# A change to a kernel

A Trainium2 kernel in raw Bass. Each change is traced through the code before it is run; then its result is given, and at the end why.

## The inputs

The reference program's inputs, by name, type and shape:

~~~text
L0_attn_hidden_states: float32 [2, 1024, 256]
L0_attn_Wq: float32 [256, 256]
L0_attn_Wk: float32 [256, 256]
L0_attn_Wv: float32 [256, 256]
L0_attn_Wo: float32 [256, 256]
L0_attn_splat_positions: float32 [16, 8, 16]
L0_attn_splat_directions: float32 [16, 8, 16]
L0_attn_splat_log_scales: float32 [16, 8]
L0_attn_splat_log_amplitudes: float32 [16, 8]
L0_attn_directional_strength: float32 []
L0_attn_position_sensitivity: float32 []
L0_attn_gsa_strength: float32 []
L0_ffn_gate_w: float32 [256, 768]
L0_ffn_up_w: float32 [256, 768]
L0_ffn_down_w: float32 [768, 256]
L0_ffn_gate_scale: float32 [768]
L0_ffn_up_scale: float32 [768]
L0_ffn_down_scale: float32 [256]
L1_attn_memory: float32 [256, 128]
L1_attn_Wq: float32 [1024, 256]
L1_attn_Wk: float32 [1024, 128]
L1_attn_Wv: float32 [1024, 128]
L1_attn_Wo: float32 [256, 1024]
L1_attn_log_beta: float32 [8]
L1_attn_g_state: float32 [256]
L1_attn_b_state: float32 [256]
L1_attn_g_mem: float32 [128]
L1_attn_b_mem: float32 [128]
L1_ffn_ln1_w: float32 [256]
L1_ffn_ln2_w: float32 [256]
L1_ffn_kv_d_w: float32 [256, 64]
L1_ffn_q_d_w: float32 [256, 64]
L1_ffn_k_u_w: float32 [64, 128]
L1_ffn_v_u_w: float32 [64, 256]
L1_ffn_q_u_w: float32 [64, 128]
L1_ffn_rope_k_w: float32 [256, 128]
L1_ffn_rope_q_w: float32 [64, 128]
L1_ffn_o_w: float32 [256, 256]
L1_ffn_sh_gate: float32 [256, 128]
L1_ffn_sh_up: float32 [256, 128]
L1_ffn_sh_down: float32 [128, 256]
L1_ffn_r_gate: float32 [7, 256, 128]
L1_ffn_r_up: float32 [7, 256, 128]
L1_ffn_r_down: float32 [7, 128, 256]
L1_ffn_router_w: float32 [256, 7]
L1_ffn_router_b: float32 [7]
~~~

## The kernel

This version passes the check below. Parts that the changes do not touch are left out, as marked.

~~~python
from collections import deque
from contextlib import ExitStack, contextmanager
from itertools import islice
import numpy as np
import concourse.bass as bass
from concourse import mybir
F32 = mybir.dt.float32
F32R = mybir.dt.float32r
BF16 = mybir.dt.bfloat16
U32 = mybir.dt.uint32
ALU = mybir.AluOpType
ACT = mybir.ActivationFunctionType
X_AXIS = mybir.AxisListType.X
P = 128
B, S, D = 2, 1024, 256
T = B * S
NT = T // P
DC = D // P
# ... lines 19 to 33 left out
class Kernel:
    def __init__(self, nc, ctx, ins, out):
        self.nc, self.ctx, self.ins, self.out = nc, ctx, ins, out
# ... lines 37 to 52 left out
    def sems(self, names):
        return [self.sem(n) for n in names.split()]
    def sb(self, name, shape, dt=F32):
        self.n += 1
        return self.scopes[-1].enter_context(self.nc.sbuf_tensor(f"{name}_{self.n}", shape, dt))
# ... lines 58 to 73 left out
class Stage:
# ... lines 75 to 83 left out
    def sp(self, e):
        pass
# ... lines 86 to 123 left out
        by = k.mask_by[:].rearrange("p a s n -> p (a s) n")
# ... lines 125 to 153 left out
class FirstNorm(Stage):
# ... lines 155 to 160 left out
            self.xn = [k.sb("xn", [P, D]) for _ in range(2)]
            self.pt = [k.ps("pt", [P, DC, P]) for _ in range(2)]
# ... lines 163 to 167 left out
    def sp(self, e):
        k = self.k
        e.dma_start(k.x[:, 0:NT // 2], k.ins["x_a"]).then_inc(self.x_loaded, 16)
        e.dma_start(k.x[:, NT // 2:], k.ins["x_b"]).then_inc(self.x_loaded, 16)
        e.dma_start(self.wv[:], k.ins["wv0"]).then_inc(self.wv_loaded, 16)
        for n, (tile, name) in enumerate(zip(self.rounding.raw, ("gate_w", "up_w", "down_w"))):
            e.dma_start(tile[:], k.ins[name]).then_inc(self.rounding.loaded, 16)
            if n == 0:
                for weight, source in self.rest.weights():
                    e.dma_start(weight[:], k.ins[source]).then_inc(self.rest.loaded, 16)
        w = self.rounding
        for tile, name in ((w.gs, "gate_s"), (w.us, "up_s"), (w.dsc, "down_s")):
            e.dma_start(tile[:], k.ins[name]).then_inc(w.scales_loaded, 16)
# ... lines 181 to 242 left out
class QueriesAndKeys(Stage):
# ... lines 244 to 270 left out
    def sp(self, e):
        k = self.k
        for n in range(self.ROUNDS):
            i, s = n // 2, n % 2
            scratch, cols = (k.rec_q, k.rec_k)[s], slice((i % 2) * 512, (i % 2) * 512 + 512)
            for c in range(DC):
                e.wait_ge(self.lo_made, 2 * n + c + 1)
                for r, t in ((0, self.hi), (HD, self.lo)):
                    h0 = (i // 2) * H + c * 8
                    e.dma_start(scratch[h0:h0 + 8, r:r + HD, cols], f32(t[s][c][:])).then_inc(self.sent[2 * s + c], 16)
            e.wait_ge(self.f_steps, 6 * (n + 1))
            for r in range(4):
                h0 = (i // 2) * H
                e.dma_start(scratch[h0:h0 + H, 2 * HD + r * NS:2 * HD + (r + 1) * NS, cols],
                            f32(self.fs[s][r][:])).then_inc(self.f_sent[s], 16)
# ... lines 286 to 429 left out
        self.gs, self.us, self.dsc = k.sb("gs", [P, FC]), k.sb("us", [P, FC]), k.sb("dsc", [P, D])
        self.loaded, self.scales_loaded, self.steps = k.sems("loaded scales_loaded steps")
# ... lines 432 to 468 left out
class SwiGLU(Stage):
# ... lines 470 to 479 left out
            self.py = [k.ps("py", [P, D]) for _ in range(2)]
# ... lines 481 to 485 left out
        self.gate_in, self.up_in, self.silu_made, self.fused, self.fh_made, self.fl_made, self.down_in, self.scaled, self.added = k.sems(
            "gate_in up_in silu_made fused fh_made fl_made down_in scaled added")
# ... lines 488 to 521 left out
    def sp(self, e):
        self.first.send(e)
# ... lines 524 to 577 left out
    def pool(self, e):
        k = self.k
        for n in range(NT):
# ... lines 581 to 583 left out
            e.tensor_tensor(k.x[:, n, :], k.x[:, n, :], self.y[n % 2][:], ALU.add).then_inc(self.added, 1)
class Together(Stage):
# ... lines 586 to 599 left out
    def sp(self, e):
        for part in self.parts:
            part.sp(e)
# ... lines 603 to 605 left out
class AttentionOperands:
    def __init__(self, k, kinds, scope, early):
# ... lines 608 to 617 left out
        self.loaded = [k.sem("loaded") for _ in range(3)]
# ... lines 619 to 629 left out
    def load(self, k, e, g):
        p = g % 3
        for w, (_, tile, at, first) in enumerate(self.of):
            u, q, keys = self.head(g, w), self.qs[p][:, tile, :], self.ks[p][:, tile, :]
            for t, r, src, n in ((q, 0, k.rec_q, 32), (q, 32, k.rec_q, 16), (keys, 0, k.rec_k, 16), (keys, 16, k.rec_k, 32)):
                e.dma_start(f32(t[at + r:at + r + n, :]), src[u, first:first + n, :]).then_inc(self.loaded[p], 16)
class AttentionStart(Stage):
# ... lines 637 to 645 left out
    def sp(self, e):
        t = self.t
        self.records.wait_stored(e)
        for p in range(t.early):
            e.wait_ge(self.made, 2 * (p + 1))
            t.load(self.k, e, p)
# ... lines 652 to 684 left out
class FirstMaxima:
    def __init__(self, k):
# ... lines 687 to 689 left out
        self.x_in, self.x_read, self.steps, self.whole, self.sent = k.sems("x_in x_read steps whole sent")
        self.px = None
    def product(self, e, n):
        if n:
            e.wait_ge(self.x_read, n)
        else:
            e.wait_ge(self.ops.loaded[0], 16 * self.ops.PARTS)
# ... lines 697 to 704 left out
    def row(self, e):
# ... lines 706 to 709 left out
        e.tensor_tensor(most[:, 0, 3::-2, :], most[:, 0, 3::-2, :], most[:, 0, 0:3:2, :],
                        ALU.subtract).then_inc(self.whole, 1)
# ... lines 712 to 730 left out
class Attention(Stage):
# ... lines 732 to 734 left out
    def __init__(self, k, operands, t, records, begun=None):
        self.k, self.ops, self.t, self.records = k, operands, t, records
        self.begun, self.before = begun, 0 if begun is None else 1
        self.order = self.ORDERS[operands.nk]
        self.vals, self.heads = k.vals, k.heads
        (self.x_in, self.x_read, self.max_whole, self.max_steps, self.row_sent, self.scored, self.exp_made, self.cut,
         self.summed, self.po_read, self.rec_steps, self.head_out) = k.sems(
            "x_in x_read max_whole max_steps row_sent scored exp_made cut summed po_read rec_steps head_out")
        self.place_made = k.sem("place_made")
        self.loaded = operands.loaded
# ... lines 745 to 765 left out
    def schedule(self):
        groups, n = self.ops.groups, len(self.blocks)
        if self.begun is None:
# ... lines 769 to 771 left out
        for g in range(groups):
            ahead = self.maxima(g + 1) if g + 1 < groups else iter(())
# ... lines 774 to 777 left out
            for what in self.order if g else self.first():
# ... lines 779 to 781 left out
                elif what == "m":
                    yield from islice(ahead, 1)
# ... lines 784 to 821 left out
    def sp(self, e):
        k, tl, t = self.k, self.ops, self.t
        for what, g, _, _ in self.units:
            if what == "load":
                if g < 3:
                    e.wait_ge(self.place_made, 2 * (g + 1 - tl.early))
                else:
                    e.wait_ge(self.scored, 48 * (g - 2))
                if g == tl.groups // B:
                    self.records.wait_stored(e)
                tl.load(k, e, g)
# ... lines 833 to 838 stand in the diff
            e.wait_ge(self.begun.sent, 16)
        e.wait_ge(self.row_sent, 16 * (tl.groups - self.before))
    def places(self, g, what, arg):
        at = self.units.index((what, g, None, arg))
        return sum(u[0] in ("max", "rows", "turn") for u in self.units[:at + 1])
    def pe(self, e):
        k, tl, ops = self.k, self.t, self.ops
        places, scores, maxed, std_place = 0, 0, -1, {}
        for what, g, w, arg in self.units:
# ... lines 848 to 851 left out
            if what == "max":
                if g > maxed:
                    e.wait_ge(self.loaded[p], 16 * ops.PARTS * (g // 3 + 1))
# ... lines 855 to 868 left out
            elif what == "scores":
# ... lines 870 to 873 left out
                if scores % 48 == 0:
                    if g or self.begun is None:
                        e.wait_ge(self.row_sent, 16 * (g + 1 - self.before))
                    else:
                        e.wait_ge(self.begun.sent, 16)
# ... lines 879 to 881 left out
                e.matmul(tl.pss[scores % 3][:, 512 - width:512], ops.ks[p][at:at + STACK + 1, tile, j * P:(j + 1) * P],
                         ops.qs[p][at:at + STACK + 1, tile, q1 - width:q1], start=fresh, stop=True,
                         skip_group_check=not fresh).then_inc(self.scored, 1)
# ... lines 885 to 906 left out
    def act(self, e):
        tl, n = self.t, len(self.blocks)
        scores = 0
        for what, g, w, arg in self.units:
            if what == "scores":
                width, _ = self.width(arg)
                e.wait_ge(self.scored, scores + 1)
# ... lines 914 to 923 left out
    def dve(self, e):
        tl = self.t
        places, turns, rec, most_steps = 0, 0, Steps(self.rec_steps), Steps(self.max_steps)
        for what, g, w, arg in self.units:
# ... lines 928 to 933 left out
            elif what == "rows":
# ... lines 935 to 937 left out
                if self.ops.nk == 2:
                    most_steps(least)
                    e.wait_ge(self.max_steps, most_steps.n)
                    e.tensor_tensor(most[:, 0, 3::-2, :], most[:, 0, 3::-2, :], most[:, 0, 0:3:2, :],
                                    ALU.subtract).then_inc(self.max_whole, 1)
# ... lines 943 to 990 left out
class OutputAndMemory(Stage):
    def __init__(self, k):
# ... lines 993 to 999 stand in the diff
            self.wq, self.wo = (k.sb(n, [P, HH, D]) for n in ("wq", "wo"))
            self.wk, self.wv = (k.sb(n, [P, HH, P]) for n in ("wk", "wv"))
# ... lines 1002 to 1005 left out
            self.pk, self.pv = k.ps("pk", [P, NM]), k.ps("pv", [P, NM])
            self.pa = [[k.ps("pa", [P, 2, D]) for _ in range(3)]]
# ... lines 1008 to 1026 stand in the diff
            e.wait_ge(self.o_made, t + 1)
            if t >= 3:
                e.wait_ge(self.added, t - 2)
            for c in range(DC):
                x = e.transpose(self.py[t % 3][:, 0, c * P:(c + 1) * P], self.o[t % 4][:, c * P:(c + 1) * P], k.ident[:])
            x.then_inc(self.turned, 1)
        def keys(h):
            if h:
                e.wait_ge(self.kt_made, h)
# ... lines 1036 to 1042 stand in the diff
                turn(t + 1)
            e.wait_ge(self.ot_made, t + 1)
            products(e, self.py[t % 3][:, 1], [(self.ot[t % 4][:, c, :], self.w[:, c, :])
                                               for c in range(DC)]).then_inc(self.y_in, 1)
        e.wait_ge(self.mem_normed, MC)
# ... lines 1048 to 1050 left out
        e.wait_ge(self.loaded, 128)
        e.wait_ge(self.mt_made, 1)
        e.wait_ge(self.added, NT)
# ... lines 1054 to 1068 left out
    def act(self, e):
        k = self.k
        for t in range(NT):
            if t == 12:
                e.wait_ge(self.mem_var, 1)
                half_root(k, e, self.mm.var).then_inc(self.mem_root, 1)
                e.wait_ge(self.loaded, 128)
                e.activation(self.beta[:], self.beta[:], ACT.Exp).then_inc(self.beta_made, 1)
            e.wait_ge(self.turned, t + 1)
            if t >= 4:
                e.wait_ge(self.y_in, t - 3)
            e.activation(self.ot[t % 4][:], self.py[t % 3][:, 0].rearrange("p (c q) -> p c q", c=DC),
                         ACT.Copy).then_inc(self.ot_made, 1)
        e.wait_ge(self.beta_halved, 1)
# ... lines 1083 to 1098 left out
        half_root(k, e, k.hop_scale).then_inc(self.h_roots, 1)
        half_root(k, e, k.rms).then_inc(self.h_roots, 1)
    def dve(self, e):
        k = self.k
        mem, of_x, of_h = Steps(self.mem_steps), Steps(self.x_steps), Steps(self.h_steps)
        for t in range(NT):
            if t == 8:
                e.wait_ge(self.loaded, 128)
                self.mm.start(e, self.mem, mem, range(MC))
                self.mm.finish(e, mem, self.mem_var)
            if t == 14:
                e.wait_ge(self.mem_root, 1)
                mem(e.reciprocal(self.mm.var[:], self.mm.var[:]))
                e.wait_ge(self.beta_made, 1)
                e.tensor_scalar(self.beta[:], self.beta[:], 0.5, None, ALU.mult).then_inc(self.beta_halved, 1)
                e.wait_ge(self.mem_steps, mem.n)
                for m in range(MC):
                    e.tensor_scalar(self.mn[:, m, :], self.mem[:, m, :], self.mm.mean[:, m:m + 1], self.mm.var[:, m:m + 1],
                                    ALU.subtract, ALU.mult).then_inc(self.mem_normed, 1)
            e.wait_ge(self.y_in, t + 1)
            e.tensor_tensor(k.x[:, t, :], k.x[:, t, :], self.py[t % 3][:, 1], ALU.add).then_inc(self.added, 1)
            if t:
                e.wait_ge(self.added, t)
# ... lines 1122 to 1124 left out
        e.wait_ge(self.added, NT)
# ... lines 1126 to 1137 left out
        for h in range(HH):
            for t in (2 * h, 2 * h + 1):
                e.tensor_scalar(k.h[:, t, :], k.x[:, t, :], self.mx.mean[:, t:t + 1], self.mx.var[:, t:t + 1],
                                ALU.subtract, ALU.mult).then_inc(self.h_made, 1)
# ... lines 1142 to 1149 left out
        of_h(e.tensor_copy(k.hop_mean[:], mean[:]))
        of_h(e.tensor_tensor(mean[:], mean[:], mean[:], ALU.mult))
        of_h(e.tensor_copy(k.hop_scale[:], var[:]))
        e.wait_ge(self.h_steps, of_h.n)
        e.tensor_tensor(k.rms[:], mean[:], var[:], ALU.add).then_inc(self.h_squares, 1)
        for n, root in enumerate((k.hop_scale, k.rms)):
            e.wait_ge(self.h_roots, n + 1)
            of_h(e.reciprocal(root[:], root[:]))
    def pool(self, e):
        for t in range(NT):
            if t >= 4:
                e.wait_ge(self.turned, t - 3)
            e.tensor_copy(self.o[t % 4][:].rearrange("p (h d) -> p h d", h=H),
                          self.heads[:, t // QT * H:(t // QT + 1) * H, t % QT, :]).then_inc(self.o_made, 1)
class Hopfield(Stage):
# ... lines 1165 to 1173 left out
                 26: [(22, 0), (22, 1)], 27: [(23, 0)]}
    def __init__(self, k):
        self.k = k
# ... lines 1177 to 1183 stand in the diff
            self.sw = [k.sb("sw", [P, 2, HH, NM]) for _ in range(self.CHAINS + 1)]
            self.ra, self.rp = [k.sb("ra", [P, NM, 2]) for _ in range(7)], [k.sb("rp", [P, NM, 2]) for _ in range(6)]
            self.top = [k.sb("top", [P, 16, 8]) for _ in chains]
# ... lines 1187 to 1190 left out
            self.tau = [k.sb("tau", [P, 16]) for _ in range(3)]
            self.m2, self.root, self.rec = ([k.sb(n, [P, w, 16]) for w in (1, 2)] for n in "m2 root rec".split())
            self.inv, self.w, self.y = (k.sb(n, [P, 2, 16]) for n in "inv w y".split())
# ... lines 1194 to 1203 stand in the diff
            "least_made first_made joint_made first_asked joint_asked first_root joint_root move_made next_move_made")
        self.summed, self.spread_made, self.pool_steps = k.sems("summed spread_made pool_steps")
    def tile(self, g, i):
        return 2 * (g % 4 + 4 * (g // 12)) + i
# ... lines 1208 to 1233 left out
        return [[] for _ in range(self.PAIRS + 1)]
    def view(self, g, q):
# ... lines 1236 to 1245 stand in the diff
        def turn(g, q):
            n = 8 * g + q
            e.wait_ge(self.cut_made, n + 1)
            if n >= 2:
                e.wait_ge(self.wt_made, n - 1)
            if q < 2 and self.begins(g + 4):
                e.wait_ge(self.xt_made, self.tile(g + 4, q) + 1)
            for h in range(2):
                for c in range(2):
                    x = e.transpose(self.pt[n % 2][:, 2 * h + c, :], self.view(g, q)[:, h, c * P:(c + 1) * P], k.ident[:])
            x.then_inc(self.turned, 1)
        def scores(g, i, half):
            n, step = 4 * g + 2 * i + half, g // 4 % 3
            if n >= 2:
                e.wait_ge(self.s_made, n - 1)
            if step:
                e.wait_ge(self.wt_made, 8 * (g - 4) + 4 * i + 2 * half + 2)
            else:
                e.wait_ge(self.xt_made, 2 * (g % 4 + 4 * (g // 12)) + i + 1)
            rhs = k.again if step else k.to_scores
            for h in range(4):
                for c in range(2):
                    lhsT = self.turned_view(g - 4, i, 4 * half + h, c) if step else self.xt[g % 4][:, i, c, :]
                    x = e.matmul(self.pss[n % 2][:, h, :], lhsT, rhs[:, 4 * half + h, c, :], start=c == 0, stop=c == 1)
            x.then_inc(self.scored, 1)
        def result(g, i, h):
# ... lines 1272 to 1276 left out
                x = e.matmul(self.pz[i][:], self.turned_view(g, i, h, c), k.to_out[:, h, c, :],
                             start=(h, c) == (0, 0), stop=(h, c) == (HH - 1, 1))
            if h == HH - 1:
# ... lines 1280 to 1286 stand in the diff
                e.wait_ge(self.wt_made, 8 * (g - 4))
            for c in range(DC):
                x = e.transpose(self.pt[i][:, c, :], self.xn[n % 2][:, c * P:(c + 1) * P], k.ident[:])
            x.then_inc(self.state_in, 1)
        for i in range(2):
            state(0, i)
        for beat in range(-1, self.n + 3):
            results, q = self.results(beat), 0
            for what in self.PE_ORDER:
# ... lines 1296 to 1304 left out
                elif what == "x":
                    if self.begins(beat + 2):
                        for i in range(2):
                            state(beat + 2, i)
                elif beat + 1 < self.n:
                    scores(beat + 1, *divmod("abcd".index(what), 2))
    def act(self, e):
        e.drain()
        ra = 0
        def relus(g, r, q, n):
            self.wait_negated(e, g, r)
            if n >= 7:
                e.wait_ge(self.ra_read, n - 6)
# ... lines 1318 to 1320 left out
            x.then_inc(self.ra_made, 1)
# ... lines 1322 to 1328 left out
        def square(g, q):
            n = 8 * g + q
            e.wait_ge(self.turned, n + 1)
            e.activation(self.view(g, q).rearrange("p h n -> p (h n)"), self.pt[n % 2][:].rearrange("p a t -> p (a t)"),
                         ACT.Square).then_inc(self.wt_made, 1)
        def scores(g, i, half):
            n = 4 * g + 2 * i + half
            e.wait_ge(self.scored, n + 1)
            if self.ends(g - 5):
                e.wait_ge(self.y_in, self.tile(g - 5, i) + 1)
            e.activation(self.sw[g % 5][:, i, 4 * half:4 * half + 4, :], self.pss[n % 2][:], ACT.Copy).then_inc(self.s_made, 1)
        def cut(g, q):
# ... lines 1341 to 1344 left out
            x.then_inc(self.cut_made, 1)
# ... lines 1346 to 1372 left out
    def pool(self, e):
        e.drain()
        k = self.k
        e.memset(self.carry[:], 1.0).then_inc(self.consts, 1)
        for n in range(8):
            e.memset(self.share[:, n:n + 1], -1.0 / (n + 1)).then_inc(self.consts, 1)
            e.memset(self.spread[:, n:n + 1], (n + 1) ** -0.5).then_inc(self.consts, 1)
        e.wait_ge(self.consts, 17)
        e.memset(self.carry[:].rearrange("p (h n) -> p h n", n=8)[:, :, 0], 0.0).then_inc(self.consts, 1)
        rp, taus = 0, 0
        def state(g):
            for i in range(2):
                n = self.tile(g, i)
                if n >= 2:
                    e.wait_ge(self.state_in, n - 1)
                e.tensor_scalar(self.xn[n % 2][:], k.h[:, n, :], k.hop_mean[:, n:n + 1], k.hop_scale[:, n:n + 1],
                                ALU.subtract, ALU.mult).then_inc(self.xn_made, 1)
        def most(g, r):
            nonlocal rp, taus
            self.wait_negated(e, g, r)
            e.tensor_scalar(self.tau[r][:], self.negated(g, r), -1.0, 0.0, ALU.mult, ALU.add).then_inc(self.tau_made, 1)
# ... lines 1394 to 1398 left out
            e.wait_ge(self.tau_made, taus)
            for q in range(self.BY_ACT, self.PAIRS):
                if rp >= 6:
                    e.wait_ge(self.rp_read, rp - 5)
# ... lines 1403 to 1405 left out
                x.then_inc(self.rp_made, 1)
                rp += 1
        def spread(g):
            e.wait_ge(self.summed, g + 1)
            e.tensor_tensor(self.sums[:], self.sums[:], self.share[:].unsqueeze(1).to_broadcast([P, 16, 8]),
                            ALU.mult).then_inc(self.pool_steps, 1)
# ... lines 1412 to 1418 stand in the diff
                most(rounds[2], 2)
            if 1 <= beat <= self.n:
                spread(beat - 1)
            if 1 in rounds:
                most(rounds[1], 1)
            if self.begins(beat + 1):
                state(beat + 1)
            if 0 in rounds:
                most(rounds[0], 0)
    def start(self, e, g):
        e.wait_ge(self.top_made, 16 * (g + 1))
# ... lines 1430 to 1435 left out
    def first_step(self, e, g, step, read_a, read_p):
# ... lines 1437 to 1441 left out
        e.wait_ge(self.ra_read, read_a)
        e.wait_ge(self.rp_read, read_p)
# ... lines 1444 to 1455 left out
        at = step(e.tensor_tensor(root, z, root, ALU.subtract))
# ... lines 1457 to 1462 left out
    def joint_step(self, e, beat, step, read_a, read_p):
# ... lines 1464 to 1472 left out
        e.wait_ge(self.ra_read, read_a)
        e.wait_ge(self.rp_read, read_p)
# ... lines 1475 to 1489 left out
        at = step(e.tensor_tensor(y, z_old, z, ALU.subtract))
# ... lines 1491 to 1521 left out
    def dve(self, e):
        e.drain()
# ... lines 1524 to 1530 stand in the diff
                pass
        def moments(g, r, between):
            st = self.st[(g + 1 + r) % 2][:, r]
            pool, act = range(self.BY_ACT, self.PAIRS), range(self.BY_ACT)
            for q in [*pool, *act] if r != 1 else [*act, *pool]:
                if q < self.BY_ACT:
                    e.wait_ge(self.ra_made, self.bn_a + 1)
                    e.bn_stats(st[:, q, :], self.ra[self.bn_a % 7][:].rearrange("p n h -> p (n h)")).then_inc(self.ra_read, 1)
                    self.bn_a += 1
                else:
                    e.wait_ge(self.rp_made, self.bn_p + 1)
                    e.bn_stats(st[:, q, :], self.rp[self.bn_p % 6][:].rearrange("p n h -> p (n h)")).then_inc(self.rp_read, 1)
# ... lines 1543 to 1546 left out
        def largest(g, i, half, between):
            n = 4 * g + 2 * i + half
            e.wait_ge(self.s_made, n + 1)
            for h in range(4 * half, 4 * half + 4):
                e.max(self.top[g % 4][:, 8 * i + h, :], self.sw[g % 5][:, i, h, :]).then_inc(self.top_made, 1)
                next(between, None)
        def state(g, i):
            n = self.tile(g, i)
            e.wait_ge(self.state_in, n + 1)
# ... lines 1556 to 1563 stand in the diff
            e.wait_ge(self.y_in, n + 1)
            e.tensor_tensor(k.x[:, n, :], k.x[:, n, :], self.pz[i][:], ALU.add).then_inc(self.y_out, 1)
        for i in range(2):
            state(0, i)
        late = iter(())
        for beat in self.beats():
# ... lines 1570 to 1583 left out
            if w is not None:
                largest(w, 0, 0, joint)
            if self.begins(beat + 1):
                for i in range(2):
                    state(beat + 1, i)
            if w is not None:
# ... lines 1590 to 1596 left out
            if w is not None:
# ... lines 1598 to 1601 left out
class LatentProjections(Stage):
    PARTS = ((0, 0), (1, 0), (0, 1), (1, 1))
    stores_go_on = True
    def __init__(self, k, operands, place):
# ... lines 1606 to 1610 left out
        with k.scope():
# ... lines 1612 to 1615 left out
            self.xn = [k.sb("xn", [P, D]) for _ in range(8)]
# ... lines 1617 to 1619 left out
            self.pt = [k.ps("pt", [P, DC, P]) for _ in range(2)]
# ... lines 1621 to 1623 left out
        (self.ln_loaded, self.wd_loaded, self.w_loaded, self.rope_loaded, self.hi_made, self.lo_made, self.xn_by_dve,
         self.xn_by_act, self.turned, self.xh_made, self.xl_made, self.vals_clear, self.cleared, self.down, self.dh_made,
         self.dl_made, self.a_in, self.b_in, self.ta_made, self.tb_made, self.summed, self.th_made, self.tl_made,
         self.v_in, self.v_out) = k.sems(
            "ln_loaded wd_loaded w_loaded rope_loaded hi_made lo_made xn_by_dve xn_by_act turned xh_made xl_made vals_clear "
# ... lines 1629 to 1632 left out
    def sp(self, e):
        k, ops = self.k, self.operands
        e.dma_start(self.ln1[:], k.ins["ln1_w"]).then_inc(self.ln_loaded, 16)
        for n, src, _ in self.names:
            e.dma_start(self.raw[n][:], k.ins[src]).then_inc(self.wd_loaded if n == "wd" else self.w_loaded, 16)
        for tile, src in ((self.cos, "rope_cos"), (self.sin, "rope_sin")):
            e.dma_start(tile[:], k.ins[src][:, 0:S]).then_inc(self.rope_loaded, 16)
        for i in range(NB):
            for n, (s, c) in enumerate(self.PARTS):
                scratch, h0 = (k.rec_q, k.rec_k)[s], (i // 2) * H + c * 8
                e.wait_ge(self.tl_made, 4 * i + n + 1)
                for r, t in ((0, self.th), (HD, self.tl)):
                    e.dma_start(scratch[h0:h0 + 8, r:r + HD, (i % 2) * 512:(i % 2) * 512 + 512],
                                f32(t[n])).then_inc(self.sent[n], 16)
            if i == 1:
                for n in range(4):
                    e.wait_ge(self.sent[n], 64)
                e.wait_ge(self.cleared, 2)
                ops.load(k, e, 0)
        for g in range(1, ops.early):
            e.wait_ge(self.cleared, 2 * (g + 1))
            ops.load(k, e, g)
# ... lines 1655 to 1657 left out
    def pe(self, e):
        k, hi, lo = self.k, self.hi, self.lo
        def turn(t):
# ... lines 1661 to 1668 left out
            x.then_inc(self.turned, 1)
# ... lines 1670 to 1722 left out
    def act(self, e):
        k = self.k
        def high(t):
            i, ts = t // 4, slice(t % 4 * P, (t % 4 + 1) * P)
            e.wait_ge(self.turned, t + 1)
# ... lines 1728 to 1732 left out
        def norm(t):
            if t >= 8:
                e.wait_ge(self.turned, t - 7)
            e.activation(self.xn[t % 8][:], k.h[:, t, :], ACT.Copy, scale=k.rms[:, t:t + 1]).then_inc(self.xn_by_act, 1)
# ... lines 1737 to 1760 left out
        e.wait_ge(self.w_loaded, 16 * (len(self.names) - 1))
# ... lines 1762 to 1787 left out
    def dve(self, e):
        k = self.k
        def low(t):
            i, ts = t // 4, slice(t % 4 * P, (t % 4 + 1) * P)
            e.wait_ge(self.xh_made, DC * (t + 1))
            for c in range(DC):
                e.scalar_tensor_tensor(self.xl[i % 2][:, c, ts], self.pt[t % 2][:, c, :], self.ln1[:, c:c + 1],
                                       f32(self.xh[i % 2][:, c, ts]), ALU.mult, ALU.subtract).then_inc(self.xl_made, 1)
        def latents(i):
            e.wait_ge(self.dh_made, i + 1)
            e.tensor_tensor(self.dl[i % 2][:], self.pd[:], f32(self.dh[i % 2][:]), ALU.subtract).then_inc(self.dl_made, 1)
        def turned(i, n):
# ... lines 1800 to 1807 left out
        def rest(i, n):
            m = 4 * i + n
            e.wait_ge(self.th_made, m + 1)
            e.scalar_tensor_tensor(self.tl[n], self.ta[m % 2][:], 1.0 if self.PARTS[n][0] else HD ** -0.5,
                                   f32(self.th[n]), ALU.mult, ALU.subtract).then_inc(self.tl_made, 1)
        for t in range(4):
            e.tensor_scalar(self.xn[t][:], k.h[:, t, :], k.rms[:, t:t + 1], None, ALU.mult).then_inc(self.xn_by_dve, 1)
# ... lines 1815 to 1817 left out
        for m, (n, _, _) in enumerate(self.names):
            e.wait_ge(self.hi_made, m + 1)
            e.tensor_tensor(self.lo[n][:], self.raw[n][:], f32(self.hi[n][:]), ALU.subtract).then_inc(self.lo_made, 1)
# ... lines 1821 to 1860 left out
class OutputAndExperts(Stage):
    TURN, LOGITS = 9, 11
    def __init__(self, k):
# ... lines 1864 to 1866 left out
        with k.scope():
# ... lines 1868 to 1874 left out
            self.xn = [k.sb("xn", [P, D]) for _ in range(8)]
# ... lines 1876 to 1883 left out
            with k.scope():
# ... lines 1885 to 1887 left out
                self.pt = [k.ps("pt", [P, DC, P]) for _ in range(2)]
# ... lines 1889 to 1891 left out
            self.py = [k.ps("py", [P, D]) for _ in range(4)]
        (self.wo_loaded, self.small_loaded, self.loaded, self.dw_loaded, self.o_made, self.o_turned, self.ot_made,
         self.o_in, self.added, self.stats, self.var_made, self.squares, self.root_made, self.rms_made, self.xn_made,
         self.turned, self.xh_made, self.xl_made, self.xs_made, self.logits_in, self.logits_out, self.hi_made,
         self.lo_made, self.steps, self.sig_made, self.gate_in, self.up_in, self.silu_made, self.fused, self.h_added,
         self.y_in, self.y_read, self.dh_made, self.dl_made, self.zh_made, self.zl_made, self.shared) = k.sems(
            "wo_loaded small_loaded loaded dw_loaded o_made o_turned ot_made o_in added stats var_made squares root_made "
            "rms_made xn_made turned xh_made xl_made xs_made logits_in logits_out hi_made lo_made steps sig_made gate_in "
            "up_in silu_made fused h_added y_in y_read dh_made dl_made zh_made zl_made shared")
    def sp(self, e):
        k = self.k
        e.dma_start(self.wo[:], k.ins["lat_o"]).then_inc(self.wo_loaded, 16)
        for tile, name in ((self.ln2, "ln2_w"), (self.rb, "router_b"), (self.rw, "router_w")):
            e.dma_start(tile[:], k.ins[name]).then_inc(self.small_loaded, 16)
        for tile, name in ((self.g, "moe_gate"), (self.u, "moe_up")):
            e.dma_start(tile[:], k.ins[name]).then_inc(self.loaded, 16)
        e.dma_start(self.dw[:], k.ins["moe_down"]).then_inc(self.dw_loaded, 16)
    def steps_before(self):
        return range(NT + self.LOGITS)
    def pe(self, e):
        k = self.k
        def turn(t):
            e.wait_ge(self.o_made, t + 1)
            if t >= 4:
                e.wait_ge(self.added, t - 3)
# ... lines 1917 to 1923 stand in the diff
            t = u
            if t + 2 < NT:
# ... lines 1926 to 1931 stand in the diff
            if 0 <= t < NT:
                e.wait_ge(self.xn_made, t + 1)
                if t >= 2:
                    e.wait_ge(self.xl_made, DC * (t - 1))
                for c in range(DC):
                    x = e.transpose(self.pt[t % 2][:, c, :], self.xn[t % 8][:, c * P:(c + 1) * P], k.ident[:])
                x.then_inc(self.turned, 1)
# ... lines 1939 to 1947 left out
        e.wait_ge(self.added, NT)
        e.wait_ge(self.xl_made, DC * NT)
        e.wait_ge(self.logits_out, NT)
        def down(m):
# ... lines 1952 to 1956 left out
            for t in range(4):
# ... lines 1958 to 1960 left out
                products(e, self.py[t][:], [(zh[:, ts], self.dh[:, n, :]), (zh[:, ts], self.dl[:, n, :]),
                                            (zl[:, ts], self.dh[:, n, :])]).then_inc(self.y_in, 1)
# ... lines 1963 to 1979 left out
    def act(self, e):
        k = self.k
        for u in self.steps_before():
            t = u
            if t < NT:
# ... lines 1985 to 1987 left out
                e.activation(self.ot[t % 4][:], self.po[t % 4][:, 0].rearrange("p (c q) -> p c q", c=DC),
                             ACT.Copy).then_inc(self.ot_made, 1)
# ... lines 1990 to 1993 left out
            if 0 <= b < NT // 4 and u % 4 == 3:
                e.wait_ge(self.rms_made, b + 1)
                for t in range(4 * b, 4 * b + 4):
                    if t >= 8:
                        e.wait_ge(self.turned, t - 7)
                    e.activation(self.xn[t % 8][:], k.h[:, t, :], ACT.Copy, scale=k.rms[:, t:t + 1]).then_inc(self.xn_made, 1)
            t = u - self.TURN
            if 0 <= t < NT:
                if t == 0:
                    e.wait_ge(self.small_loaded, 48)
                e.wait_ge(self.turned, t + 1)
                for c in range(DC):
                    e.activation(self.xh[:, c, t * P:(t + 1) * P], self.pt[t % 2][:, c, :], ACT.Copy,
                                 scale=self.ln2[:, c:c + 1]).then_inc(self.xh_made, 1)
            if u == 5 or u == 8:
                e.wait_ge(self.loaded, 32)
# ... lines 2010 to 2016 left out
        for m in range(NB * NE):
# ... lines 2018 to 2023 left out
            if m >= 3:
                e.wait_ge(self.y_in, 4 * (m - 2))
# ... lines 2026 to 2059 left out
    def dve(self, e):
# ... lines 2061 to 2066 left out
        for u in self.steps_before():
            t = u
            if t < NT:
                e.wait_ge(self.o_in, t + 1)
                e.tensor_tensor(k.h[:, t, :], k.h[:, t, :], self.po[t % 4][:, 1], ALU.add).then_inc(self.added, 1)
            t = u - 1
            if 0 <= t < NT:
                e.wait_ge(self.added, t + 1)
# ... lines 2075 to 2086 left out
            if 0 <= t < NT:
                e.wait_ge(self.xh_made, DC * (t + 1))
                for c in range(DC):
                    e.scalar_tensor_tensor(self.xl[:, c, t * P:(t + 1) * P], self.pt[t % 2][:, c, :], self.ln2[:, c:c + 1],
                                           f32(self.xh[:, c, t * P:(t + 1) * P]), ALU.mult,
                                           ALU.subtract).then_inc(self.xl_made, 1)
# ... lines 2093 to 2099 left out
        def down(m):
            i, n = m // NE, m % NE
            for t in range(4):
                u = 4 * i + t
                col = self.wts[:, u, n - 1:n] if n else self.total[:, u:u + 1]
                e.wait_ge(self.y_in, 4 * m + t + 1)
# ... lines 2106 to 2131 left out
    def pool(self, e):
        k = self.k
        for t in range(NT):
            e.tensor_copy(self.o[t][:].rearrange("p (h d) -> p h d", h=H),
                          self.heads[:, t // QT * H:(t // QT + 1) * H, t % QT, :]).then_inc(self.o_made, 1)
        for m, (lo, raw, hi) in enumerate(((self.gl, self.g, self.gh), (self.ul, self.u, self.uh))):
            e.wait_ge(self.hi_made, m + 1)
            for n in range(NE):
                w = slice(n * P, (n + 1) * P)
                e.tensor_tensor(lo[:, :, w], raw[:, :, w], f32(hi[:, :, w]), ALU.subtract).then_inc(self.lo_made, 1)
# ... lines 2142 to 2147 left out
        def low(m):
            e.wait_ge(self.zh_made, m + 1)
            if m >= 3:
                e.wait_ge(self.y_in, 4 * (m - 2))
            e.tensor_tensor(self.zl[m % 3][:], self.hz[m % 3][:], f32(self.zh[m % 3][:]), ALU.subtract).then_inc(self.zl_made, 1)
        def add(t):
            e.tensor_tensor(k.x[:, t, :], k.x[:, t, :], k.h[:, t, :], ALU.add).then_inc(self.h_added, 1)
        def low_down(n):
            e.tensor_tensor(self.dl[:, n, :], self.dw[:, n, :], f32(self.dh[:, n, :]), ALU.subtract).then_inc(self.dl_made, 1)
# ... lines 2157 to 2159 left out
        e.wait_ge(self.added, NT)
# ... lines 2161 to 2174 left out
class Store(Stage):
    def __init__(self, k):
        self.k, self.stored = k, k.sem("stored")
    def sp(self, e):
# ... lines 2179 to 2188 stand in the diff
    k.hop_mean, k.hop_scale, k.rms = k.sb("hop_mean", [P, NT]), k.sb("hop_scale", [P, NT]), k.sb("rms", [P, NT])
    out = [Constants(k)]
    with ExitStack() as kept:
        with k.scope():
            k.blend = k.sb("blend", [P, 4, 4])
            opening = FirstMaxima(k)
            with ExitStack() as held:
                with k.scope():
# ... lines 2197 to 2201 left out
                        out += [FirstNorm(k, rest, weights), rest]
                    operands = AttentionOperands(k, ["std", "gsa"], held, 2)
                    opening.ops = operands
# ... lines 2205 to 2210 stand in the diff
            k.again, k.to_out = (k.sb_right(kept, n, [P, HH, 2, NM], F32) for n in ("again", "to_out"))
            through = k.used()
            last = OutputAndMemory(k)
# ... lines 2214 to 2228 left out
def two_layer_kernel(nc, ins, out):
    with ExitStack() as ctx:
        k = Kernel(nc, ctx, ins, out)
# ... lines 2232 to 2253 left out
        def sync(e):
            for n, stage in enumerate(todo):
                if stage.stores_go_on:
                    e.sem_inc(k.stage_end, 1)
                stage.sp(e)
# ... lines 2259 to 2266 left out
def layout(a):
# ... lines 2268 to 2278 left out
    o["wv0"], o["wo0"] = rows(f["L0_attn_Wv"].T), rows(f["L0_attn_Wo"].T)
    pos, dirs = f["L0_attn_splat_positions"], f["L0_attn_splat_directions"]
    for name, t in (("splat_pos", pos), ("splat_dir", dirs), ("neg_half", None)):
        m = np.zeros((D, H * NS), np.float32)
        for h in range(H):
            m[h * HD:(h + 1) * HD, h * NS:(h + 1) * NS] = -0.5 if t is None else t[h].T
# ... lines 2285 to 2333 left out
def kernel(**inputs):
# ... lines 2335 to 2338 left out
    ins = {n: nc.dram_tensor("in_" + n, a.shape, mybir.dt.from_np(a.dtype), kind="ExternalInput").ap()
# ... lines 2340 to 2344 left out
~~~

## The check

Each version is built for the chip and then run in the instruction-level simulator with its race detector on. The run must end, and the outputs must be finite and agree with the reference within bounds. A version can fail by a data race, a semaphore race, a deadlock, NaN or inf, wrong values, a read of memory that it has not written, or a refusal by the build. The simulator fills memory that was never written with NaN and refuses most reads of bytes that still belong to an earlier tile.

## Change 1, to the kernel above

~~~diff
--- before.py
+++ after.py
@@ -833,6 +833,8 @@
             elif what == "rows":
                 e.wait_ge(self.x_read, self.places(g, "rows", None))
                 e.dma_start(rows_of(tl, g), f32(t.rows[g % 2][:])).then_inc(self.row_sent, 16)
+        if self.begun is not None:
+            e.dma_start(k.ahead[:], k.ins["wo0"]).then_inc(k.ahead_loaded, 16)
         for p in range(3):
             e.wait_ge(self.loaded[p], 16 * tl.PARTS * len(range(p, tl.groups, 3)))
         if self.begun is not None:
@@ -993,7 +995,7 @@
         self.k = k
         self.heads = k.heads
         with k.scope():
-            self.w = k.sb("w", [P, DC, D])
+            self.w = k.ahead
             self.o = [k.sb("o", [P, D]) for _ in range(4)]
             self.ot = [k.sb("ot", [P, DC, P]) for _ in range(4)]
             self.mem = k.sb("mem", [P, MC, P])
@@ -1008,19 +1010,21 @@
             with k.scope():
                 self.py = [k.ps("py", [P, 2, D]) for _ in range(3)]
             self.pa.append([k.ps("pa", [P, 2, D]) for _ in range(3)])
-        (self.w_loaded, self.loaded, self.o_made, self.turned, self.ot_made, self.y_in, self.added, self.mem_steps,
+        (self.loaded, self.o_made, self.turned, self.ot_made, self.y_in, self.added, self.mem_steps,
          self.mem_var, self.mem_root, self.beta_made, self.beta_halved, self.mem_normed, self.mem_turned, self.mt_made,
          self.k_in, self.kt_made, self.vt_made, self.folded, self.a_out, self.c_out, self.x_steps, self.x_var,
          self.x_root, self.h_made, self.h_steps, self.h_squares, self.h_roots) = k.sems(
-            "w_loaded loaded o_made turned ot_made y_in added mem_steps mem_var mem_root beta_made beta_halved mem_normed "
+            "loaded o_made turned ot_made y_in added mem_steps mem_var mem_root beta_made beta_halved mem_normed "
             "mem_turned mt_made k_in kt_made vt_made folded a_out c_out x_steps x_var x_root h_made h_steps h_squares "
             "h_roots")
     def sp(self, e):
-        e.dma_start(self.w[:], self.k.ins["wo0"]).then_inc(self.w_loaded, 16)
         for tile, name in ((self.mem, "memory"), (self.gm, "g_mem"), (self.bm, "b_mem"), (self.beta, "log_beta"),
                            (self.wk, "hop_k"), (self.wv, "hop_v"), (self.wq, "hop_q"), (self.wo, "hop_o")):
             e.dma_start(tile[:], self.k.ins[name]).then_inc(self.loaded, 16)
+        e.dma_start(self.k.gs[:], self.k.ins["g_state"]).then_inc(self.k.state_loaded, 16)
+        e.dma_start(self.k.bs[:], self.k.ins["b_state"]).then_inc(self.k.state_loaded, 16)
         e.wait_ge(self.loaded, 128)
+        e.wait_ge(self.k.state_loaded, 32)
     def pe(self, e):
         k = self.k
         def turn(t):
@@ -1036,7 +1040,7 @@
                 e.wait_ge(self.vt_made, h)
             e.matmul(self.pk[:], self.wk[:, h, :], self.mt[:], start=True, stop=True)
             e.matmul(self.pv[:], self.wv[:, h, :], self.mt[:], start=True, stop=True).then_inc(self.k_in, 1)
-        e.wait_ge(self.w_loaded, 16)
+        e.wait_ge(k.ahead_loaded, 16)
         turn(0)
         for t in range(NT):
             if t + 1 < NT:
@@ -1177,7 +1181,6 @@
         self.n = self.CHAINS * self.GROUPS * self.STEPS
         chains = range(self.CHAINS)
         with k.scope():
-            self.gs, self.bs = k.sb("gs", [P, DC]), k.sb("bs", [P, DC])
             self.carry, self.share, self.spread = k.sb("carry", [P, 128]), k.sb("share", [P, 8]), k.sb("spread", [P, 8])
             self.xn = [k.sb("xn", [P, D]) for _ in range(2)]
             self.xt = [k.sb("xt", [P, 2, DC, P]) for _ in chains]
@@ -1194,10 +1197,10 @@
             self.pss = [k.ps("pss", [P, 4, NM]) for _ in range(2)]
             self.pt = [k.ps("pt", [P, 4, P]) for _ in range(2)]
             self.pz = [k.ps("pz", [P, D]) for _ in range(2)]
-        (self.loaded, self.consts, self.tau_made, self.xn_made, self.state_in, self.xt_made, self.scored, self.s_made, self.top_made,
+        (self.xn_first, self.consts, self.tau_made, self.xn_made, self.state_in, self.xt_made, self.scored, self.s_made, self.top_made,
          self.ra_made, self.rp_made, self.ra_read, self.rp_read, self.cut_made, self.turned, self.wt_made,
          self.y_in, self.y_out, self.math) = k.sems(
-            "loaded consts tau_made xn_made state_in xt_made scored s_made top_made ra_made rp_made ra_read rp_read cut_made "
+            "xn_first consts tau_made xn_made state_in xt_made scored s_made top_made ra_made rp_made ra_read rp_read cut_made "
             "turned wt_made y_in y_out math")
         (self.least_made, self.first_made, self.joint_made, self.first_asked, self.joint_asked, self.first_root,
          self.joint_root, self.move_made, self.next_move_made) = k.sems(
@@ -1236,10 +1239,6 @@
         return self.sw[g % 5][:, q // 4, 2 * (q % 4):2 * (q % 4) + 2, :]
     def turned_view(self, g, i, h, c):
         return self.sw[g % 5][:, i, h, c * P:(c + 1) * P]
-    def sp(self, e):
-        e.dma_start(self.gs[:], self.k.ins["g_state"]).then_inc(self.loaded, 16)
-        e.dma_start(self.bs[:], self.k.ins["b_state"]).then_inc(self.loaded, 16)
-        e.wait_ge(self.loaded, 32)
     def pe(self, e):
         e.drain()
         k = self.k
@@ -1280,7 +1279,10 @@
                 x.then_inc(self.y_in, 1)
         def state(g, i):
             n = self.tile(g, i)
-            e.wait_ge(self.xn_made, n + 1)
+            if n < 2:
+                e.wait_ge(self.xn_first, n + 1)
+            else:
+                e.wait_ge(self.xn_made, n - 1)
             if n >= 2:
                 e.wait_ge(self.xt_made, n - 1)
             if g >= 4:
@@ -1412,7 +1414,6 @@
             e.wait_ge(self.pool_steps, g + 1)
             e.tensor_tensor(self.sums[:], self.sums[:], self.spread[:].unsqueeze(1).to_broadcast([P, 16, 8]),
                             ALU.add).then_inc(self.spread_made, 1)
-        state(0)
         for beat in self.beats():
             rounds = {r: g for g, r in self.rounds(beat)}
             if 2 in rounds:
@@ -1524,7 +1525,11 @@
         k = self.k
         step = Steps(self.math)
         self.bn_a, self.bn_p = 0, 0
-        e.wait_ge(self.loaded, 32)
+        for i in range(2):
+            n = self.tile(0, i)
+            e.tensor_scalar(self.xn[n % 2][:], k.h[:, n, :], k.hop_mean[:, n:n + 1], k.hop_scale[:, n:n + 1],
+                            ALU.subtract, ALU.mult).then_inc(self.xn_first, 1)
+        e.wait_ge(k.state_loaded, 32)
         e.wait_ge(self.consts, 18)
         def finish(ops):
             for _ in ops:
@@ -1556,8 +1561,8 @@
             if g >= 12:
                 e.wait_ge(self.scored, 4 * (g - 11))
             for c in range(DC):
-                x = e.tensor_scalar(self.xt[g % 4][:, i, c, :], self.pt[i][:, c, :], self.gs[:, c:c + 1],
-                                    self.bs[:, c:c + 1], ALU.mult, ALU.add)
+                x = e.tensor_scalar(self.xt[g % 4][:, i, c, :], self.pt[i][:, c, :], k.gs[:, c:c + 1],
+                                    k.bs[:, c:c + 1], ALU.mult, ALU.add)
             x.then_inc(self.xt_made, 1)
         def result(g, i):
             n = self.tile(g, i)
@@ -1917,7 +1922,6 @@
             for c in range(DC):
                 x = e.transpose(self.po[t % 4][:, 0, c * P:(c + 1) * P], self.o[t][:, c * P:(c + 1) * P], k.ident[:])
             x.then_inc(self.o_turned, 1)
-        e.wait_ge(self.wo_loaded, 16)
         turn(0)
         turn(1)
         for u in self.steps_before():
@@ -1926,6 +1930,8 @@
                 turn(t + 2)
             if t < NT:
                 e.wait_ge(self.ot_made, t + 1)
+                if t == 0:
+                    e.wait_ge(self.wo_loaded, 16)
                 products(e, self.po[t % 4][:, 1], [(self.ot[t % 4][:, c, :], self.wo[:, c, :])
                                                    for c in range(DC)]).then_inc(self.o_in, 1)
             t = u - self.TURN
@@ -2179,10 +2185,12 @@
         e.dma_start(self.k.out, self.k.x[:]).then_inc(self.stored, 16)
         e.wait_ge(self.stored, 16)
 def stages(k):
+    k.ahead_loaded, k.state_loaded = k.sems("ahead_loaded state_loaded")
     first = k.used()
     k.rec_q = k.nc.dram_tensor("rec_q", [B * H, REC, S], F32, kind="Internal").ap()
     k.rec_k = k.nc.dram_tensor("rec_k", [B * H, REC, S], F32, kind="Internal").ap()
     k.x = k.sb("x", [P, NT, D])
+    k.gs, k.bs = k.sb("gs", [P, DC]), k.sb("bs", [P, DC])
     k.vals = k.sb("vals", [P, NT, H, 32])
     place = k.vals[:].rearrange("p t h d -> p (t h d)")
     k.h, half = place[:, 0:NT * D].rearrange("p (t d) -> p t d", t=NT), place[:, NT * D:]
@@ -2205,6 +2213,7 @@
                     start = AttentionStart(k, operands, rest)
                     out.append(Together(start, SwiGLU(k, weights, start, opening)))
                 k.heads = k.sb("heads", [P, B * H, QT, HD])
+                k.ahead = k.sb("ahead", [P, DC, D])
                 with k.scope():
                     out.append(Attention(k, operands, AttentionTiles(k, operands), rest, opening))
             k.to_scores = half.rearrange("p (h m n) -> p h m n", h=HH, m=2)
~~~

### Trace

1. The hunks in order:
- `Attention.sp`: when `begun` is set, a DMA of `wo0` into `k.ahead`, `k.ahead_loaded` +16.
- `OutputAndMemory.__init__`: `self.w` becomes `k.ahead`; semaphore `w_loaded` goes.
- `OutputAndMemory.sp`: the `wo0` DMA goes; `g_state` and `b_state` load into `k.gs` and `k.bs`, `state_loaded` +32, with a wait.
- `OutputAndMemory.pe`: waits `ahead_loaded` 16.
- `Hopfield.__init__`: local `gs`, `bs` go; `loaded` is replaced by `xn_first`. `Hopfield.sp` goes.
- `Hopfield.pe` `state`: tiles 0 and 1 wait `xn_first`; the others wait `xn_made` at `n - 1`.
- `Hopfield.pool`: `state(0)` goes. `Hopfield.dve`: writes `xn[0]`, `xn[1]` itself, and reads `k.gs`, `k.bs`.
- `OutputAndExperts.pe`: the `wo_loaded` wait moves to the first product.
- `stages`: two semaphores, `k.gs`, `k.bs`, `k.ahead`.

2. Lifetime of `k.ahead`. Does it outlive its writer and reader? Its `k.sb` uses `self.scopes[-1]`. The line stands beside `k.heads`, outside the inner scope holding `FirstNorm` and `SwiGLU`, and inside the scope that holds `k.blend`. `last = OutputAndMemory(k)` is at the indentation of `k.blend`, so that scope is still open. The `held` stack closes before it, but `held` is passed to `AttentionOperands`, not to this `sb`. `AttentionTiles` opens after `k.ahead` in a nested scope, so it cannot overlap. The attribute also exists before the constructor reads it.

3. Does the `wo0` DMA hit bytes still in use? The area may be the released area of `SwiGLU` or `FirstNorm`. The DMA is issued after all `self.units`. Those units include loads that wait, for g >= 3, on `scored` at `48 * (g - 2)`, produced by this stage's PE; the row DMAs wait `x_read`. So issue comes well into the stage. DMA reads of old tiles: the stores of `rest` are waited by `self.records.wait_stored(e)` in `AttentionStart.sp`, and `FirstMaxima` is outside the inner scope. The general stage handover lies mostly in omitted lines 2232 to 2253. `k.heads` and the attention tiles depend on that same handover, and the new DMA comes later than their first writes.

4. Who waits for `k.ahead`? `Attention.sp` does not wait for it. `OutputAndMemory` keeps the same tile, and PE executes `e.wait_ge(k.ahead_loaded, 16)` before `turn(0)` and before any `self.w[:, c, :]`. One DMA gives exactly 16, and the Trainium skill's DMA page says the full 16 means all data landed. The later attention is the one for which `begun=None` is the default; if it is so built, the DMA happens once. Attention with `opening` is the printed one. The next stage's new tiles cannot alias `k.ahead` while its scope is open, so a late landing hurts nothing. Shape `[P, DC, D]` and source are those of the removed load.

5. `k.gs`, `k.bs`. They are allocated next to `k.x`, so they are live throughout. Writers: two DMAs in `OutputAndMemory.sp`, 16 each. Both waits on `state_loaded` are at 32, the full total, so no partial count can satisfy them. Hopfield's DVE waits 32 before `state(0, i)` reads `k.gs[:, c:c + 1]`. Both are fp32 `[P, 1]` pointer scalars, legal for Vector. The remaining `self.loaded` DMAs number 8 (mem, gm, bm, beta, wk, wv, wq, wo), 8*16 = 128, matching the wait at 128.

6. Removing `Hopfield.sp`. The base `Stage.sp` is `pass`, so the sync loop still has a callable. The only printed Hopfield wait on `loaded` was on DVE, and it is replaced. No other printed Hopfield line uses `self.gs` or `self.loaded`.

7. First normalised tiles on DVE. Inputs: `k.h[:, 0, :]`, `k.h[:, 1, :]`, `k.hop_mean`, `k.hop_scale`. `k.hop_scale` is last written by `of_h(e.reciprocal(root[:], root[:]))` on DVE at the end of `OutputAndMemory.dve`, with no wait on `h_steps` printed after it. Is this a same-engine stale scalar read? The Trainium skill's Vector engine page warns that a `[P,1]` statistic can be read stale without a semaphore. Here `Hopfield.dve` opens with `e.drain()` before the new `tensor_scalar`. The PSUM page states that drain waits for the engine to go fully idle, so the reciprocals have landed. `k.h` and `hop_mean` are also DVE writes before that drain. This closes by `e.drain()`.

8. Memory under `xn`. The new DVE writes precede the waits on `state_loaded` and `consts`. Formerly DVE touched Hopfield tiles after `consts` 18. Could another engine still be reading the previous stage's tiles there? Pool's first writes to `self.carry` likewise follow only `e.drain()` within the stage, so entry safety comes from the omitted stage code. The printed lines show no engine exempted; `stores_go_on` concerns sync only, and `OutputAndMemory.sp` has no stores and waits all its loads.

9. Counts for `xn`. DVE makes tile 0 (`xn_first` 1) and tile 1 (2). PE `state(0, 0)` waits 1, `state(0, 1)` waits 2. Pool `state(1)`: n = 2 waits `state_in` >= 1, so PE has finished reading `xn[0]`; it writes `xn[0]` and `xn_made` becomes 1. PE for n = 2 waits `n - 1` = 1. For n = 3: Pool waits `state_in` 2, makes 2; PE waits 2. A later group g = 12 has tile 8: seven Pool writes (2..8) give 7, PE waits 7. If the last tile is 15, it gives 14 and waits 14. The DVE write to `xn[0]` is ordered before Pool's overwrite through `xn_first`, then the PE transpose, then `state_in`.

10. Does Pool still produce group 0 a second time, or miss group 1? The loop runs `state(beat + 1)` when it begins. A beat of -1 would have produced group 0 twice in the passing code; the preceding `state(0)` and the matching DVE prologue show a loop starting from group 1. The body of `beats()` is omitted, but PE too runs `state(0, i)` and then `state(beat + 2, i)` from beat -1, hence group 1 onward.

11. Could a cycle arise? DVE issues the two norms before any wait. Pool's 18 constants wait only on `consts` 17, all its own: 1 + 16 = 17, then one more. PE gets `xn_first`, raises `state_in` 1 and 2, and DVE `state(0, i)` proceeds. Pool reaches group 1 at its first beat with one less prerequisite than before. No edge points back to `xn_first`.

12. `OutputAndExperts`. `turn` reads `self.o` and `k.ident` only. The first use of `self.wo` is in `products` at u = 0, and `if t == 0: e.wait_ge(self.wo_loaded, 16)` stands directly before it. PE then continues in order. Only one DMA feeds that semaphore.

13. Space. `k.ahead` adds 2*256*4 = 2048 bytes per partition during the first attention; in `OutputAndMemory` it replaces an equal tile. `gs` and `bs` add 16 bytes plus any padding everywhere except in Hopfield, where they replace local ones. The attention total cannot be formed, since its tiles are in omitted lines. Semaphores grow by one net (+2, -1, one renamed). The uses of `first` and `through` after line 2213 are omitted.

14. Weighing. No printed ordering or count fails. The riskiest new access is the DVE read of `k.hop_scale` just after its own reciprocal, closed by `e.drain()` at the head of `Hopfield.dve`; the early write to `xn` rests on the stage handover. What remains is unseen space in the attention stage. The forecast is a pass.

Verdict before the run: it passes the check (chance of passing: 83 in 100).

### Result

The version passed the check.

## Why change 1 passed

A near version failed with a semaphore race:

~~~text
SemaphoreRace: Pool (I-25413) increments semaphore 171:rec_steps_231 from 2 to 3 and is not ordered after PE (I-5509)'s wait for it >= 2, which can be met by DVE (I-20429) (incremented it to 2) and also by this update: on hardware the wait may pass after either.
~~~

From that version to this one:

~~~diff
--- before.py
+++ after.py
@@ -1198,8 +1198,8 @@
             self.pt = [k.ps("pt", [P, 4, P]) for _ in range(2)]
             self.pz = [k.ps("pz", [P, D]) for _ in range(2)]
-        (self.consts, self.tau_made, self.xn_made, self.state_in, self.xt_made, self.scored, self.s_made, self.top_made,
+        (self.xn_first, self.consts, self.tau_made, self.xn_made, self.state_in, self.xt_made, self.scored, self.s_made, self.top_made,
          self.ra_made, self.rp_made, self.ra_read, self.rp_read, self.cut_made, self.turned, self.wt_made,
          self.y_in, self.y_out, self.math) = k.sems(
-            "consts tau_made xn_made state_in xt_made scored s_made top_made ra_made rp_made ra_read rp_read cut_made "
+            "xn_first consts tau_made xn_made state_in xt_made scored s_made top_made ra_made rp_made ra_read rp_read cut_made "
             "turned wt_made y_in y_out math")
         (self.least_made, self.first_made, self.joint_made, self.first_asked, self.joint_asked, self.first_root,
@@ -1280,5 +1280,8 @@
         def state(g, i):
             n = self.tile(g, i)
-            e.wait_ge(self.xn_made, n + 1)
+            if n < 2:
+                e.wait_ge(self.xn_first, n + 1)
+            else:
+                e.wait_ge(self.xn_made, n - 1)
             if n >= 2:
                 e.wait_ge(self.xt_made, n - 1)
@@ -1526,5 +1529,5 @@
             n = self.tile(0, i)
             e.tensor_scalar(self.xn[n % 2][:], k.h[:, n, :], k.hop_mean[:, n:n + 1], k.hop_scale[:, n:n + 1],
-                            ALU.subtract, ALU.mult).then_inc(self.xn_made, 1)
+                            ALU.subtract, ALU.mult).then_inc(self.xn_first, 1)
         e.wait_ge(k.state_loaded, 32)
         e.wait_ge(self.consts, 18)
~~~

The easiest place to break is the `xn` handover, since DVE now writes tiles 0 and 1 while Pool writes from tile 2.

In the near version both engines raised `xn_made`, and PE waited `n + 1`. PE's wait for tile 1 is >= 2. Pool's guard for tile 2 is only `e.wait_ge(self.state_in, n - 1)`, that is 1, which `state(0, 0)` satisfies. Nothing printed makes Pool wait for PE's second wait or for DVE's second write. DVE's first increment plus Pool's could therefore make 2 while `xn[1]` was unwritten.

The message fits: Pool goes from 2 to 3, PE waits >= 2, and DVE made the 2. It prints `rec_steps_231`, so that semaphore 171 is `xn_made` here, under an earlier owner's name, is likely. The three differing places are all about this count.

Now DVE alone raises `xn_first`, and PE waits 1 and 2 on it. Pool alone raises `xn_made`, and PE waits `n - 1`: 1 for tile 2, 7 for tile 8. The `state_in` waits still guard both slots against overwriting.

The deciding rule is the one behind the message: an increment that a wait does not count, but by which it can also be met, must be ordered after that wait or after the increments that it counts. The scalar read of `hop_scale` is covered by `e.drain()`, which the Trainium skill's PSUM page says waits for the engine to go idle. No chip run is shown.

The trace in hindsight. The forecast was right. Step 9 decided it: its counts recompute correctly, 1 and 2 on `xn_first`, then 1, 2, 7 and 14 on `xn_made`. It did not ask what one shared count would allow, and step 14 ranked the `hop_scale` read above it, so the main risk was counted but not named.

Step 6 is false in "The only printed Hopfield wait on `loaded` was on DVE": the removed `Hopfield.sp` also held `e.wait_ge(self.loaded, 32)`, so there were two. This harms nothing, as both are gone.

Steps 3 and 8 rest on the left-out stage handover, step 10 and "at its first beat" in step 11 on the left-out `beats()`, and step 13 could not form the total. The result settles these for the build and the simulator.

To carry over. When the first writes of a rotating buffer move to another engine, check whether the old producer's next increment can meet the consumer's wait for the moved writes; if it can, a semaphore per producer with both counts rebased keeps each wait unambiguous.
